# A change to a kernel

A Trainium2 kernel in Tile. Each change is traced through the code before it is run; then its result is given, and at the end why.

## The inputs

From the reference program:

~~~python
kernel_name = 'mk_adaln_d1_jaxref_r4_b07c2d'
_drawn_inputs = setup_inputs
def setup_inputs(seed: int=0):
    np.random.seed(seed)
    _w = jnp.asarray
    def _L0_attn_setup():
        import jax, jax.numpy as jnp
        import numpy as np
        B, P, D = (8, 256, 256)
        H, N = (16, 64)
        key = jax.random.key(seed)
        k1, k2, k3 = jax.random.split(key, 3)
        inputs = jax.random.normal(k1, (B, P, D), dtype=jnp.float32)
        w_qkv = jax.random.normal(k2, (H, 3, D, N), dtype=jnp.float32) * 0.05
        w_o = jax.random.normal(k3, (N * H, D), dtype=jnp.float32) * 0.05
        return {'inputs': inputs, 'w_qkv': w_qkv, 'w_o': w_o}
    _L0_attn_in = _L0_attn_setup()
    def _L0_ffn_setup():
        import jax, jax.numpy as jnp
        import numpy as np
        B, S, HID, DFF, E, K = (4, 512, 256, 1024, 8, 512)
        key = jax.random.key(seed)
        ks = jax.random.split(key, 4)
        sc_h = 1.0 / np.sqrt(HID)
        sc_f = 1.0 / np.sqrt(DFF)
        return {'x': jax.random.normal(ks[0], (B, S, HID), jnp.float32), 'router_w': jax.random.normal(ks[1], (HID, E), jnp.float32) * sc_h, 'router_b': jnp.zeros((E,), jnp.float32), 'w1': jax.random.normal(ks[2], (E, HID, DFF), jnp.float32) * sc_h, 'b1': jnp.zeros((E, DFF), jnp.float32), 'w2': jax.random.normal(ks[3], (E, DFF, HID), jnp.float32) * sc_f, 'b2': jnp.zeros((E, HID), jnp.float32)}
    _L0_ffn_in = _L0_ffn_setup()
    _L0_c = _w((lambda *s: np.random.randn(*s).astype(np.float32) * 0.05)(8, 256))
    _L0_wmod = _w((lambda *s: np.random.randn(*s).astype(np.float32) * 0.05)(256, 6 * 256) * 256 ** (-0.5))
    _d = {'L0_attn_inputs': _L0_attn_in['inputs'], 'L0_attn_w_qkv': _L0_attn_in['w_qkv'], 'L0_attn_w_o': _L0_attn_in['w_o'], 'L0_ffn_router_w': _L0_ffn_in['router_w'], 'L0_ffn_router_b': _L0_ffn_in['router_b'], 'L0_ffn_w1': _L0_ffn_in['w1'], 'L0_ffn_b1': _L0_ffn_in['b1'], 'L0_ffn_w2': _L0_ffn_in['w2'], 'L0_ffn_b2': _L0_ffn_in['b2'], 'L0_c': _L0_c, 'L0_wmod': _L0_wmod}
    _x0 = _d['L0_attn_inputs']
    _d['L0_attn_inputs'] = jax.random.normal(jax.random.fold_in(jax.random.key(seed), 1), (8, 1024, 256), dtype=_x0.dtype)
    del _x0
    return _d
def setup_inputs(seed=0):
    import zlib
    import numpy as np
    out = dict(_drawn_inputs(seed))
    spreads = {'L0_ffn_router_b': (0.0, 2.0), 'L0_ffn_b1': (0.0, 2.0), 'L0_ffn_b2': (0.0, 2.0)}
    factors = {'L0_attn_w_qkv': 3.036, 'L0_attn_w_o': 3.014}
    for name, (base, spread) in spreads.items():
        noise = np.random.default_rng([zlib.crc32(name.encode()), seed]).standard_normal(out[name].shape)
        drawn = base * np.exp(spread * noise) if base else spread * noise
        out[name] = jnp.asarray(drawn.astype(out[name].dtype))
    for name, factor in factors.items():
        out[name] = (out[name] * factor).astype(out[name].dtype)
    return out
~~~

## The kernel

This version passes the check below. Parts that the changes do not touch are left out, as marked.

~~~python
from contextlib import ExitStack
import concourse.bass as bass
import concourse.tile as tile
from concourse import mybir
from concourse._compat import with_exitstack
from concourse.masks import make_identity, make_upper_triangular
F32 = mybir.dt.float32
BF16 = mybir.dt.bfloat16
I32 = mybir.dt.int32
AF = mybir.ActivationFunctionType
ALU = mybir.AluOpType
AX = mybir.AxisListType
PSUM = bass.MemoryType.PSUM
DRAM = bass.MemoryType.DRAM
P = 128
EPS = 1e-5
@with_exitstack
def adaln_block(
    ctx: ExitStack,
    tc: tile.TileContext,
    x: bass.AP,
    w_qkv: bass.AP,
    w_o: bass.AP,
    router_w: bass.AP,
    router_b: bass.AP,
    w1: bass.AP,
    b1: bass.AP,
    w2: bass.AP,
    b2: bass.AP,
    c: bass.AP,
    wmod: bass.AP,
    out: bass.AP,
):
    nc = tc.nc
    B, S, D = x.shape
    H, _, _, N = w_qkv.shape
    E, _, F = w1.shape
    K = 512
    KC = D // P
# ... lines 40 to 46 stand in the diff
    scale = 1.0 / N**0.5
    const = ctx.enter_context(tc.tile_pool(name="const", bufs=1))
    dram = ctx.enter_context(tc.tile_pool(name="dram", bufs=1, space=DRAM))
    ident = const.tile([P, P], F32, name="ident")
    make_identity(nc, ident)
    ones = const.tile([P, P], F32, name="ones")
    nc.gpsimd.memset(ones, 1.0)
    mhalf = const.tile([P, 1], F32, name="mhalf")
# ... lines 55 to 62 stand in the diff
    modT = const.tile([P, 2 * KC, B], F32, name="modT")
    mod_d = dram.tile([B, 3 * D], F32, name="mod_d")
    gb_d = dram.tile([B, D], F32, name="gb_d")
    rows_d = dram.tile([B * S, ROW], F32, name="rows_d")
    with tc.tile_pool(name="setup", bufs=1) as sp, tc.tile_pool(
        name="setup_ps", bufs=2, space=PSUM
    ) as spp:
        wm = sp.tile([P, KC, 6 * D], F32, name="wm")
        nc.sync.dma_start(wm, wmod.rearrange("(k p) m -> p k m", p=P))
        c_sb = sp.tile([B, D], F32, name="c_sb")
        nc.scalar.dma_start(c_sb, c)
        sig = sp.tile([B, D], F32, name="sig")
        nc.scalar.activation(sig, c_sb, AF.Exp, scale=-1.0)
        nc.vector.tensor_scalar_add(sig, sig, 1.0)
        nc.vector.reciprocal(sig, sig)
        silu = sp.tile([B, D], F32, name="silu")
        nc.vector.tensor_mul(silu, c_sb, sig)
        sT = sp.tile([P, KC, B], F32, name="sT")
        for k in range(KC):
            pt = spp.tile([P, B], F32, tag="small", name=f"pt{k}")
            nc.tensor.transpose(pt, silu[:, k * P : (k + 1) * P], ident[:B, :B])
            nc.vector.tensor_copy(sT[:, k, :], pt)
        for m in range(2 * KC):
            pm = spp.tile([P, B], F32, tag="small", name=f"pm{m}")
            for k in range(KC):
                nc.tensor.matmul(
                    pm, wm[:, k, m * P : (m + 1) * P], sT[:, k, :],
                    start=(k == 0), stop=(k == KC - 1),
                )
            nc.vector.tensor_scalar_add(modT[:, m, :], pm, 1.0 if m >= KC else 0.0)
        mrow = sp.tile([B, 4 * D], F32, name="mrow")
        for h in range(2):
            pr = spp.tile([B, 2 * D], F32, tag="row", name=f"pr{h}")
            for k in range(KC):
                nc.tensor.matmul(
                    pr, sT[:, k, :], wm[:, k, (2 + 2 * h) * D : (4 + 2 * h) * D],
                    start=(k == 0), stop=(k == KC - 1),
                )
            nc.vector.tensor_copy(mrow[:, 2 * h * D : (2 * h + 2) * D], pr)
        nc.vector.tensor_scalar_add(mrow[:, 2 * D : 3 * D], mrow[:, 2 * D : 3 * D], 1.0)
        for i in (0, 3):
            g = mrow[:, i * D : (i + 1) * D]
            sign = sp.tile([B, D], F32, name=f"sign{i}")
            nc.vector.tensor_scalar(sign, g, 0.0, 2.0, op0=ALU.is_ge, op1=ALU.mult)
            size = sp.tile([B, D], F32, name=f"size{i}")
            nc.vector.scalar_tensor_tensor(size, g, -1.0, g, op0=ALU.mult, op1=ALU.max)
            nc.vector.tensor_scalar_max(size, size, 0.25)
# ... lines 110 to 336 stand in the diff
        w1_sb = wts.tile([P, KC, F], F32, tag="w1", name=f"w1_{e}")
        nc.sync.dma_start(w1_sb, w1[e].rearrange("(k p) f -> p k f", p=P))
        w2_sb = wts.tile([P, FC, D], F32, tag="w2", name=f"w2_{e}")
        nc.scalar.dma_start(w2_sb, w2[e].rearrange("(f p) d -> p f d", p=P))
        b2_sb = wts.tile([1, D], F32, tag="b2", name=f"b2_{e}")
        nc.sync.dma_start(b2_sb, b2[e : e + 1, :])
        ex_w[e] = w1_sb, w2_sb, b2_sb
    load_expert(0)
    load_expert(1)
    rt = ctx.enter_context(tc.tile_pool(name="route", bufs=1))
    lo = rt.tile([P, E, NTT], F32, name="lo")
    ids = rt.tile([P, E, NTT, 2 * KT], BF16, name="ids")
    iota_lo = rt.tile([P, P], F32, name="iota_lo")
    with tc.tile_pool(name="search", bufs=2) as se, tc.tile_pool(
        name="pos", bufs=1
    ) as po_, tc.tile_pool(name="se_ps", bufs=2, space=PSUM) as sps, tc.tile_pool(
        name="pos_ps", bufs=1, space=PSUM
    ) as pps:
        iota_i = po_.tile([P, P], I32, name="iota_i")
        nc.gpsimd.iota(iota_i, pattern=[[1, P]], base=0, channel_multiplier=0)
        nc.vector.tensor_copy(iota_lo, iota_i)
        part_i = po_.tile([P, 1], I32, name="part_i")
        nc.gpsimd.iota(part_i, pattern=[[0, 1]], base=0, channel_multiplier=1)
        part = po_.tile([P, 1], F32, name="part")
        nc.vector.tensor_copy(part, part_i)
        tile_i = po_.tile([P, E, NTT], I32, name="tile_i")
        nc.gpsimd.iota(tile_i, pattern=[[0, E], [1, NTT]], base=0, channel_multiplier=0)
        tile_no = po_.tile([P, E, NTT], F32, name="tile_no")
        nc.vector.tensor_copy(tile_no, tile_i)
        before = po_.tile([P, P], F32, name="before")
        make_upper_triangular(nc, before, 1.0, diag=False)
        thr = po_.tile([P, E], I32, name="thr")
        nc.vector.memset(thr, 0)
        for bit in range(29, -1, -1):
            cand = se.tile([P, E], I32, tag="cand", name=f"cand{bit}")
            nc.vector.tensor_scalar(cand, thr, 1 << bit, None, op0=ALU.bitwise_or)
            above = se.tile([P, E, NTT], F32, tag="above", name=f"above{bit}")
            nc.vector.tensor_tensor(
                above, scores,
                cand.bitcast(F32).unsqueeze(2).to_broadcast([P, E, NTT]), ALU.is_ge,
            )
            cnt = se.tile([P, E], F32, tag="cnt", name=f"cnt{bit}")
            nc.vector.tensor_reduce(cnt, above, AX.X, ALU.add)
            pc = sps.tile([P, E], F32, tag="pc", name=f"pc{bit}")
            nc.tensor.matmul(pc, ones, cnt, start=True, stop=True)
            keep = se.tile([P, E], I32, tag="keep", name=f"keep{bit}")
            nc.vector.tensor_scalar(
                keep, pc, float(K), float(1 << bit), op0=ALU.is_ge, op1=ALU.mult
            )
            nc.vector.tensor_tensor(thr, thr, keep, ALU.bitwise_or)
        thr_b = thr.bitcast(F32).unsqueeze(2).to_broadcast([P, E, NTT])
        mask = po_.tile([P, 2, E, NTT], F32, name="mask")
        gt, eq = mask[:, 0], mask[:, 1]
        nc.vector.tensor_tensor(gt, scores, thr_b, ALU.is_gt)
        nc.vector.tensor_tensor(eq, scores, thr_b, ALU.is_equal)
        p_in = pps.tile([P, 2, E * NTT], F32, name="p_in")
        p_tot = pps.tile([P, 2, E * NTT], F32, name="p_tot")
        for i in range(2):
            m = mask[:, i].rearrange("p e t -> p (e t)")
            nc.tensor.matmul(p_tot[:, i, :], ones, m, start=True, stop=True)
            nc.tensor.matmul(p_in[:, i, :], before, m, start=True, stop=True)
        run = po_.tile([P, 2 * E, NTT], F32, name="run0")
        tot = p_tot.rearrange("p i (e t) -> p (i e) t", t=NTT)
        nc.vector.tensor_copy(run, tot)
        step = 1
        while step < NTT:
            nxt = po_.tile([P, 2 * E, NTT], F32, name=f"run{step}", tag=f"run{step.bit_length() % 2}")
            nc.vector.tensor_copy(nxt[:, :, :step], run[:, :, :step])
            nc.vector.tensor_add(nxt[:, :, step:], run[:, :, step:], run[:, :, : NTT - step])
            run, step = nxt, 2 * step
        pos = po_.tile([P, 2 * E, NTT], F32, name="pos")
        nc.vector.tensor_sub(pos, run, tot)
        nc.vector.tensor_add(
            pos, pos, p_in.rearrange("p i (e t) -> p (i e) t", t=NTT)
        )
        n_gt = run[:, :E, NTT - 1 :].to_broadcast([P, E, NTT])
        nc.vector.tensor_add(pos[:, E:], pos[:, E:], n_gt)
        slot = po_.tile([P, E, NTT], F32, name="slot")
        far = po_.tile([P, E, NTT], F32, name="far")
        nc.vector.tensor_add(far, gt, eq)
        nc.vector.tensor_scalar(far, far, -16384.0, 16384.0, op0=ALU.mult, op1=ALU.add)
        nc.vector.tensor_mul(slot, pos[:, :E], gt)
        nc.vector.tensor_add(slot, slot, far)
        nc.vector.tensor_mul(far, pos[:, E:], eq)
        nc.vector.tensor_add(slot, slot, far)
        hi = po_.tile([P, E, NTT], F32, name="hi")
        nc.vector.tensor_single_scalar(hi, slot, float(P), op=ALU.is_ge)
        for i in range(2, KT):
            nc.vector.scalar_tensor_tensor(
                hi, slot, float(i * P), hi, op0=ALU.is_ge, op1=ALU.add
            )
        nc.vector.scalar_tensor_tensor(lo, hi, -float(P), slot, op0=ALU.mult, op1=ALU.add)
        for i in range(KT):
            nc.vector.scalar_tensor_tensor(
                ids[:, :, :, i], hi, float(i), tile_no, op0=ALU.is_equal, op1=ALU.mult
            )
            nc.vector.tensor_scalar(
                ids[:, :, :, KT + i], hi, float(i), part, op0=ALU.is_equal, op1=ALU.mult
            )
    G = 16
    ew = ctx.enter_context(tc.tile_pool(name="ework", bufs=2))
    ps_ids = ctx.enter_context(tc.tile_pool(name="ps_ids", bufs=1, space=PSUM))
    ps_x = ctx.enter_context(tc.tile_pool(name="ps_x", bufs=2, space=PSUM))
    ps_h = ctx.enter_context(tc.tile_pool(name="ps_h", bufs=3, space=PSUM))
    ps_o = ctx.enter_context(tc.tile_pool(name="ps_o", bufs=2, space=PSUM))
    out_rows = out.rearrange("b s d -> (b s) d")
    chosen = {}
    def choose(e):
        pi = ps_ids.tile([P, 2 * KT], F32, tag="pi", name=f"pi{e}")
        for g in range(NTT // G):
            hot = ew.tile([P, G, P], BF16, tag="hot", name=f"hot{e}_{g}")
            nc.vector.tensor_tensor(
                hot,
                iota_lo.unsqueeze(1).to_broadcast([P, G, P]),
                lo[:, e, g * G : (g + 1) * G].unsqueeze(2).to_broadcast([P, G, P]),
# ... lines 452 to 459 left out
        parts = ew.tile([P, 2 * KT], F32, tag="parts", name=f"parts{e}")
        nc.vector.tensor_copy(parts, pi)
        tok = ew.tile([P, KT], I32, tag="tok", name=f"tok{e}")
        nc.vector.scalar_tensor_tensor(
            tok, parts[:, :KT], float(P), parts[:, KT:], op0=ALU.mult, op1=ALU.add
        )
        bat = ew.tile([P, KT], I32, tag="bat", name=f"bat{e}")
        nc.vector.tensor_single_scalar(
            bat, tok, S.bit_length() - 1, op=ALU.arith_shift_right
        )
        rows, gbs = [], []
        for j in range(KT):
            row = ew.tile([P, ROW], F32, tag=f"row{j}", name=f"erow{e}_{j}")
            nc.gpsimd.indirect_dma_start(
                out=row, out_offset=None, in_=rows_d,
                in_offset=bass.IndirectOffsetOnAxis(ap=tok[:, j : j + 1], axis=0),
            )
            gb = ew.tile([P, D], F32, tag=f"gb{j}", name=f"gb{e}_{j}")
# ... lines 478 to 481 left out
            rows.append(row)
            gbs.append(gb)
        chosen[e] = tok, rows, gbs
    def expert(e):
        tok, rows, gbs = chosen.pop(e)
        w1_sb, w2_sb, b2_sb = ex_w.pop(e)
        xT = ew.tile([P, KC, K], F32, tag="xT", name=f"xT{e}")
        for k in range(KC):
            px = ps_x.tile([P, K], F32, tag="px", name=f"px{e}_{k}")
            for j in range(KT):
                nc.tensor.transpose(
                    px[:, j * P : (j + 1) * P], rows[j][:, k * P : (k + 1) * P], ident
# ... lines 494 to 496 left out
        for f in range(FC):
            ph = ps_h.tile([P, K], F32, tag="ph", name=f"ph{e}_{f}")
            for k in range(KC):
                nc.tensor.matmul(
                    ph, w1_sb[:, k, f * P : (f + 1) * P], xT[:, k, :],
                    start=(k == 0), stop=(k == KC - 1),
                )
            nc.scalar.activation(h1[:, f, :], ph, AF.Relu, bias=b1_sb[:, e, f : f + 1])
        for j in range(KT):
            po = ps_o.tile([P, D], F32, tag="po", name=f"peo{e}_{j}")
            for f in range(FC):
                nc.tensor.matmul(
                    po, h1[:, f, j * P : (j + 1) * P], w2_sb[:, f, :],
                    start=(f == 0), stop=False,
                )
            nc.tensor.matmul(po, ones[:1, :], b2_sb, start=False, stop=True)
            eo = ew.tile([P, D], F32, tag="eo", name=f"eo{e}_{j}", bufs=4)
            nc.vector.scalar_tensor_tensor(
                eo, po, rows[j][:, D + e : D + e + 1], gbs[j], op0=ALU.mult, op1=ALU.mult
            )
            nc.gpsimd.indirect_dma_start(
                out=out_rows,
                out_offset=bass.IndirectOffsetOnAxis(ap=tok[:, j : j + 1], axis=0),
                in_=eo, in_offset=None, compute_op=ALU.add,
            )
    choose(0)
    for e in range(E):
        if e + 1 < E:
            choose(e + 1)
        expert(e)
        if e + 2 < E:
# ... lines 528 to 533 left out
def kernel(**inputs):
# ... lines 535 to 540 left out
    arrays, args = {}, []
    for name in _INS:
        a = _np.ascontiguousarray(inputs[name])
        arrays[f"in_{name}_dram"] = a
        args.append(nc.dram_tensor(f"in_{name}_dram", a.shape, _mybir.dt.from_np(a.dtype), kind="ExternalInput").ap())
    for i, (shape, dtype) in enumerate(_OUTS):
        dt = _mybir.dt.from_np(_np.dtype(dtype))
        args.append(nc.dram_tensor(f"out_{i}_dram", shape, dt, kind="ExternalOutput").ap())
    with _tile.TileContext(nc) as tc:
        adaln_block(tc, *args)
# ... lines 551 to 553 left out
~~~

## The check

Each version is built for the chip and then run in the instruction-level simulator with its race detector on. The run must end, and the outputs must be finite and agree with the reference within bounds. A version can fail by a data race, a semaphore race, a deadlock, NaN or inf, wrong values, a read of memory that it has not written, or a refusal by the build. The simulator fills memory that was never written with NaN and refuses most reads of bytes that still belong to an earlier tile. Tile gives a tile its slot at its first write; tiles of one tag take their slots in the order in which the code first writes them, while other ready work may be reordered; a deadlock over slots is found when the kernel is built. The race detector takes semaphore waits and drains, with what follows from them, as order. Queue order serves between TensorE's matmuls and transposes, except in the row-tile case below; on another engine it does not order a compute instruction's write after an earlier compute instruction's read, whatever the distance. It also counts as data races, when nothing orders them, two engines on one PSUM bank and 32-partition quadrant, reads included; two matmuls from different row tiles of one tiling mode into one bank and quadrant; and two Pool instructions in which different Q7 cores both read or both write the same 16 partitions, the cores being counted from each operand's start partition. A wait on an engine's compute instruction covers its earlier compute instructions. Most reads of SBUF or PSUM bytes last written under another tensor's name are refused, padding included.

## Change 1, to the kernel above

~~~diff
--- before.py
+++ after.py
@@ -40,7 +40,7 @@
     NT = S // P
     NTT = B * NT
     NP = H // 2
-    QB = 256
+    QB = 512
     FC = F // P
     KT = K // P
     ROW = D + E
@@ -55,8 +55,14 @@
     nc.gpsimd.memset(mhalf, -0.5)
     rw = const.tile([P, KC, E], F32, name="rw")
     nc.sync.dma_start(rw, router_w.rearrange("(k p) e -> p k e", p=P))
-    rb = const.tile([1, E], F32, name="rb")
-    nc.sync.dma_start(rb, router_b.rearrange("(o e) -> o e", o=1))
+    rb = const.tile([P, E], F32, name="rb")
+    nc.sync.dma_start(rb, router_b.rearrange("(o e) -> o e", o=1).to_broadcast([P, E]))
+    ident_b = const.tile([P, P], BF16, name="ident_b")
+    nc.vector.tensor_copy(ident_b, ident)
+    three = const.tile([P, P], BF16, name="three")
+    nc.vector.memset(three, 0.0)
+    for j in range(2):
+        nc.vector.memset(three[j * N : j * N + 3, :], 1.0)
     b1_sb = const.tile([P, E, FC], F32, name="b1_sb")
     nc.sync.dma_start(b1_sb, b1.rearrange("e (f p) -> p e f", p=P))
     scores = const.tile([P, E, NTT], F32, name="scores")
@@ -110,227 +116,395 @@
             nc.vector.scalar_tensor_tensor(g, sign, -1.0, size, op0=ALU.add, op1=ALU.mult)
         nc.sync.dma_start(mod_d, mrow[:, : 3 * D])
         nc.sync.dma_start(gb_d, mrow[:, 3 * D :])
-    def rstd_of(pool, mv, name):
-        ve = pool.tile([P, 1], F32, tag="ve", name=f"ve_{name}")
-        nc.gpsimd.tensor_scalar(ve, mv[:, 1:2], EPS, 1.0, op0=ALU.add, op1=ALU.mult)
-        rs = pool.tile([P, 1], F32, tag="rs", name=f"rs_{name}")
-        nc.gpsimd.tensor_tensor(rs, ve, mhalf, ALU.pow)
+    def rstd_of(pool, mv, n, name):
+        ve = pool.tile([P, n], F32, tag="ve", name=f"ve_{name}")
+        nc.gpsimd.tensor_scalar(ve, mv[:, :, 1], EPS, 1.0, op0=ALU.add, op1=ALU.mult)
+        rs = pool.tile([P, n], F32, tag="rs", name=f"rs_{name}")
+        nc.gpsimd.tensor_tensor(rs, ve, mhalf[:, :1].to_broadcast([P, n]), ALU.pow)
         return rs
-    def normed(pool, src, name):
-        st = pool.tile([P, nc.vector.BN_STATS_DIM], F32, tag="st", name=f"st_{name}")
-        nc.vector.bn_stats(st, src)
-        mv = pool.tile([P, nc.vector.BN_AGGR_DIM], F32, tag="mv", name=f"mv_{name}")
-        nc.vector.bn_aggr(mv, st)
-        rs = rstd_of(pool, mv, name)
-        xn = pool.tile([P, D], F32, tag="xn", name=f"xn_{name}")
+    def stats_of(pool, src, n, name):
+        mv = pool.tile([P, n, nc.vector.BN_AGGR_DIM], F32, tag="mv", name=f"mv_{name}")
+        for i in range(n):
+            st = pool.tile([P, nc.vector.BN_STATS_DIM], F32, tag="st", name=f"st_{name}_{i}")
+            nc.vector.bn_stats(st, src[:, i, :])
+            nc.vector.bn_aggr(mv[:, i, :], st)
+        return mv
+    NSU = B * NP * 2
+    LEAD = 5
+    attn = ExitStack()
+    wp = attn.enter_context(tc.tile_pool(name="wts", bufs=1))
+    work = attn.enter_context(tc.tile_pool(name="work", bufs=2))
+    small = attn.enter_context(tc.tile_pool(name="small", bufs=4))
+    ps_s = attn.enter_context(tc.tile_pool(name="ps_s", bufs=3, space=PSUM))
+    ps_av = attn.enter_context(tc.tile_pool(name="ps_av", bufs=1, space=PSUM))
+    ps_m = attn.enter_context(tc.tile_pool(name="ps_m", bufs=1, space=PSUM))
+    wq = wp.tile([P, KC, 3, H, N], F32, name="wq")
+    wo = wp.tile([P, NP, D], F32, name="wo")
+    parts_of = [wp.tile([P, 4, 2, N], BF16, name=f"parts{i}") for i in range(2)]
+    for t in parts_of:
+        nc.vector.memset(t, 0.0)
+    for a in (2, 1, 0):
+        for k in range(KC):
+            nc.scalar.dma_start(
+                wq[:, k, a],
+                w_qkv[:, a, k * P : (k + 1) * P, :].rearrange("h p n -> p h n"),
+            )
+    nc.scalar.dma_start(wo, w_o.rearrange("(i p) d -> p i d", p=P))
+    hTs, mods, qks, vs, oTs = {}, {}, {}, {}, {}
+    maxima, rows_of, probs, sums, avs = {}, {}, {}, {}, {}
+    steps = {}
+    def at(g, where, f, *args):
+        steps.setdefault((g, where), []).append((f, args))
+    def run(g, where):
+        for f, args in steps.pop((g, where), ()):
+            f(*args)
+    ln_x = {}
+    def ln_load(b, t):
+        ln_x[b, t] = small.tile([P, 2, D], F32, tag="lnx", name=f"lnx{b}_{t}", bufs=3)
+        nc.sync.dma_start(
+            ln_x[b, t], x[b, 2 * t * P : (2 * t + 2) * P, :].rearrange("(i p) d -> p i d", p=P)
+        )
+    def ln_stats(b, t):
+        xt = ln_x[b, t]
+        mv = stats_of(small, xt, 2, f"a{b}_{t}")
+        rs = rstd_of(small, mv, 2, f"a{b}_{t}")
+        ln_x[b, t] = xt, mv, rs
+    def ln_norm(b, t):
+        xt, mv, rs = ln_x[b, t]
+        for i in range(2):
+            nc.vector.tensor_scalar(
+                xt[:, i, :], xt[:, i, :], mv[:, i, 0:1], rs[:, i : i + 1],
+                op0=ALU.subtract, op1=ALU.mult,
+            )
+    def ln_out(b, t):
+        if t == 0:
+            hTs[b] = work.tile([P, KC, S], F32, tag="hT", name=f"hT{b}")
+        xt = ln_x.pop((b, t))[0]
+        pt = ps_m.tile([P, KC, 2 * P], F32, tag="mm", name=f"ptx{b}_{t}")
+        for k in range(KC):
+            for i in range(2):
+                for m in range(2):
+                    c0 = k * P + m * N
+                    nc.tensor.matmul(
+                        pt[m * N : (m + 1) * N, k, i * P : (i + 1) * P],
+                        xt[:, i, c0 : c0 + N], ident, start=True, stop=True,
+                    )
+        for k in range(KC):
+            nc.vector.tensor_scalar(
+                hTs[b][:, k, 2 * t * P : (2 * t + 2) * P], pt[:, k, :],
+                modT[:, KC + k, b : b + 1], modT[:, k, b : b + 1],
+                op0=ALU.mult, op1=ALU.add,
+            )
+    def ln_task(b, t, g):
+        at(g - 3, "load", ln_load, b, t)
+        at(g - 1, "pre", ln_stats, b, t)
+        at(g, "pre", ln_norm, b, t)
+        at(g, "m2", ln_out, b, t)
+    def qk_task(b, p, i):
+        a, half = (1, i) if i < 2 else (0, i - 2)
+        if half == 0:
+            qks[b, p, a] = work.tile([P, S], F32, tag="qk"[a], name=f"qk{a}_{b}_{p}")
+        pq = ps_m.tile([P, 512], F32, tag="mm", name=f"pq{b}_{p}_{i}")
+        sl = slice(half * 512, half * 512 + 512)
+        for k in range(KC):
+            for m in range(2):
+                nc.tensor.matmul(
+                    pq[m * N : (m + 1) * N, :], wq[:, k, a, 2 * p + m, :], hTs[b][:, k, sl],
+                    start=(k == 0), stop=(k == KC - 1),
+                )
+        if a == 0:
+            nc.scalar.mul(qks[b, p, a][:, sl], pq, scale)
+        else:
+            nc.scalar.copy(qks[b, p, a][:, sl], pq)
+    def v_task(b, g, t):
+        if t == 0:
+            vs[b, g] = work.tile([P, NT, 4 * N], F32, tag="v", name=f"v{b}_{g}")
+        pv = ps_m.tile([P, 2, 4 * N], F32, tag="mm", name=f"pv{b}_{g}_{t}")
+        for i in range(2):
+            for k in range(KC):
+                for m in range(2):
+                    t0 = (2 * t + i) * P + m * N
+                    nc.tensor.matmul(
+                        pv[m * N : (m + 1) * N, i, :], hTs[b][:, k, t0 : t0 + N],
+                        wq[:, k, 2, 4 * g : 4 * g + 4, :],
+                        start=(k == 0), stop=(k == KC - 1),
+                    )
+        nc.scalar.copy(vs[b, g][:, 2 * t : 2 * t + 2, :], pv)
+    def unit(u):
+        return u // (2 * NP), u // 2 % NP, u % 2
+    def max_mm(u, t, half):
+        b, p, h = unit(u)
+        qt, kt = qks[b, p, 0], qks[b, p, 1]
+        ps = ps_s.tile([P, 2, 512], F32, tag="s", name=f"sm{u}_{t}_{half}")
+        for j in range(2):
+            r = slice(j * N, (j + 1) * N)
+            q0 = h * QB + t * P
+            nc.tensor.matmul(
+                ps[:, j, :], qt[r, q0 : q0 + P], kt[r, half * 512 : half * 512 + 512],
+                start=True, stop=True,
+            )
+        return ps
+    def max_of(u, t, half, ps):
+        if t == 0 and half == 0:
+            maxima[u] = small.tile([P, 4, 2, 2], F32, tag="nmp", name=f"nmp{u}")
+        nc.vector.tensor_reduce(maxima[u][:, t, half, :], ps, AX.X, ALU.max, negate=True)
+    def split_max(u):
+        nmp = maxima.pop(u)
+        nm = small.tile([P, 4, 2], F32, tag="nm", name=f"nm{u}")
+        nc.vector.tensor_tensor(nm, nmp[:, :, 0, :], nmp[:, :, 1, :], ALU.min)
+        part = [parts_of[u % 2][:, :, :, i] for i in range(3)]
+        rest = small.tile([P, 4, 2], F32, tag="rest", name=f"rest{u}")
+        nc.vector.tensor_copy(part[0], nm)
+        nc.vector.tensor_sub(rest, nm, part[0])
+        nc.vector.tensor_copy(part[1], rest)
+        nc.vector.tensor_sub(part[2], rest, part[1])
+    def max_rows(u):
+        pn = ps_m.tile([P, QB], BF16, tag="mm", name=f"pn{u}")
+        for t in range(4):
+            for j in range(2):
+                nc.tensor.transpose(
+                    pn[j * N : (j + 1) * N, t * P : (t + 1) * P],
+                    parts_of[u % 2][:, t, j, :], ident_b,
+                )
+        rows_of[u] = work.tile([P, QB], BF16, tag="nr", name=f"nr{u}")
+        nc.scalar.copy(rows_of[u], pn)
+    def exp_mm(u, c):
+        b, p, h = unit(u)
+        qt, kt = qks[b, p, 0], qks[b, p, 1]
+        ps = ps_s.tile([P, 2, QB], F32, tag="s", name=f"se{u}_{c}")
+        rs = [slice(j * N, (j + 1) * N) for j in range(2)]
+        for j, r in enumerate(rs):
+            nc.tensor.matmul(
+                ps[:, j, :], kt[r, c * P : (c + 1) * P], qt[r, h * QB : (h + 1) * QB],
+                start=True, stop=False,
+            )
+        for j, r in enumerate(rs):
+            nc.tensor.matmul(
+                ps[:, j, :], three[r, :], rows_of[u][r, :], start=False, stop=True
+            )
+        return ps
+    def exp_of(u, c, ps):
+        probs[u, c] = work.tile([P, 2, QB], F32, tag="p", name=f"p{u}_{c}", bufs=8)
+        nc.scalar.activation(probs[u, c], ps, AF.Exp)
+    def values_mm(u, c):
+        b, p, h = unit(u)
+        if c == 0:
+            avs[u] = ps_av.tile([P, QB], F32, tag="av", name=f"av{u}")
+        v, pT = vs[b, p // 2], probs[u, c]
+        for j in range(2):
+            hh = 2 * (p % 2) + j
+            nc.tensor.matmul(
+                avs[u][j * N : (j + 1) * N, :], v[:, c, hh * N : (hh + 1) * N], pT[:, j, :],
+                start=(c == 0), stop=(c == NT - 1),
+            )
+    def values_out(u):
+        b, p, h = unit(u)
+        if h == 0:
+            oTs[b, p] = work.tile([P, S], F32, tag="oT", name=f"oT{b}_{p}", bufs=10)
+        nc.scalar.copy(oTs[b, p][:, h * QB : (h + 1) * QB], avs.pop(u))
+    def add_up(u, i):
+        pts = [probs.pop((u, 2 * i + k)) for k in range(2)]
+        if i % 2 == 0:
+            acc = work.tile([P, 2, QB], F32, tag="acc", name=f"acc{u}_{i}", bufs=3)
+            nc.gpsimd.tensor_tensor(acc, pts[0], pts[1], ALU.add)
+            sums.setdefault(u, []).append(acc)
+        else:
+            acc = sums[u][-1]
+            for pt in pts:
+                nc.gpsimd.tensor_tensor(acc, acc, pt, ALU.add)
+    den_d, rden_d = {}, {}
+    def den_out(u):
+        b, p, h = unit(u)
+        pd = ps_m.tile([P, QB], F32, tag="mm", name=f"pd{u}")
+        for i, acc in enumerate(sums.pop(u)):
+            for j in range(2):
+                nc.tensor.matmul(
+                    pd[j * N : (j + 1) * N, :], ones[:, :N], acc[:, j, :],
+                    start=(i == 0), stop=(i == 1),
+                )
+        den = small.tile([P, QB], F32, tag="den", name=f"den{u}", bufs=2)
+        nc.scalar.copy(den, pd)
+        if h == 0:
+            den_d[b, p] = dram.tile([2, S], F32, name=f"den_d{b}_{p}")
+        nc.sync.dma_start(den_d[b, p][:, h * QB : (h + 1) * QB], den[::N, :])
+    dens = {}
+    def den_load(b, p):
+        dens[b, p] = small.tile([P, 2 * S // P], F32, tag="dq", name=f"dq{b}_{p}", bufs=2)
+        nc.sync.dma_start(
+            dens[b, p], den_d.pop((b, p)).rearrange("j s -> (j s)").rearrange("(p c) -> p c", p=P)
+        )
+    def den_inv(b, p):
+        nc.vector.reciprocal(dens[b, p], dens[b, p])
+        rd = dram.tile([2, S], F32, name=f"rden_d{b}_{p}")
+        nc.sync.dma_start(
+            rd.rearrange("j s -> (j s)").rearrange("(p c) -> p c", p=P), dens.pop((b, p))
+        )
+        rden_d[b, p] = rd
+    def den_spread(b, p):
+        dens[b, p] = work.tile([P, S], F32, tag="rb", name=f"rb{b}_{p}", bufs=1)
+        rd = rden_d.pop((b, p))
+        for j in range(2):
+            nc.sync.dma_start(
+                dens[b, p][j * N : (j + 1) * N, :], rd[j : j + 1, :].to_broadcast([N, S])
+            )
+    def den_mul(b, p):
+        nc.vector.tensor_mul(oTs[b, p], oTs[b, p], dens.pop((b, p)))
+    o_x, o_h = {}, {}
+    def out_load(b, t):
+        if t == 0:
+            mods[b] = work.tile([P, 3, D], F32, tag="mod", name=f"mod{b}", bufs=1)
+            nc.sync.dma_start(
+                mods[b].rearrange("p m d -> p (m d)"),
+                mod_d[b : b + 1, :].to_broadcast([P, 3 * D]),
+            )
+        o_x[b, t] = small.tile([P, 1, D], F32, tag="ox", name=f"ox{b}_{t}", bufs=4)
+        nc.sync.dma_start(o_x[b, t][:, 0, :], x[b, t * P : (t + 1) * P, :])
+    def out_proj(pool, b, t):
+        n = f"{b}_{t}"
+        po = pool.tile([P, D], F32, tag="mm", name=f"po{n}")
+        for p in range(NP):
+            for m in range(2):
+                t0 = t * P + m * N
+                nc.tensor.matmul(
+                    po[m * N : (m + 1) * N, :], oTs[b, p][:, t0 : t0 + N], wo[:, p, :],
+                    start=(p == 0), stop=(p == NP - 1),
+                )
+        x1 = o_x[b, t]
+        tmp = small.tile([P, D], F32, tag="at", name=f"at{n}", bufs=2)
+        nc.vector.tensor_mul(tmp, po, mods[b][:, 0, :])
+        nc.vector.tensor_add(x1[:, 0, :], x1[:, 0, :], tmp)
+        nc.sync.dma_start(out[b, t * P : (t + 1) * P, :], x1[:, 0, :])
+        mv = stats_of(small, x1, 1, f"b{n}")
+        o_h[b, t] = mv, rstd_of(small, mv, 1, f"b{n}")
+    def out_norm(b, t):
+        n = f"{b}_{t}"
+        mv, rs = o_h[b, t]
+        x1 = o_x.pop((b, t))[:, 0, :]
+        row = small.tile([P, ROW], F32, tag="row", name=f"row{n}", bufs=8)
+        h2 = row[:, :D]
         nc.vector.tensor_scalar(
-            xn, src, mv[:, 0:1], rs, op0=ALU.subtract, op1=ALU.mult
+            h2, x1, mv[:, 0, 0:1], rs, op0=ALU.subtract, op1=ALU.mult
         )
-        return xn
-    with tc.tile_pool(name="wts", bufs=1) as wp, tc.tile_pool(
-        name="work", bufs=2
-    ) as work, tc.tile_pool(name="small", bufs=4) as small, tc.tile_pool(
-        name="ps_s", bufs=2, space=PSUM
-    ) as ps_s, tc.tile_pool(name="ps_t", bufs=2, space=PSUM) as ps_t, tc.tile_pool(
-        name="ps_1", bufs=1, space=PSUM
-    ) as ps_1:
-        wq = wp.tile([P, KC, 3, H, N], F32, name="wq")
-        wo = wp.tile([P, NP, D], F32, name="wo")
-        xs, hTs, mods = {}, {}, {}
-        def load_batch(b):
-            xs[b] = work.tile([P, NT, D], F32, tag="x", name=f"x{b}")
-            nc.sync.dma_start(xs[b], x[b].rearrange("(t p) d -> p t d", p=P))
-        load_batch(0)
-        for a in range(3):
+        nc.gpsimd.tensor_mul(h2, h2, mods[b][:, 2, :])
+        nc.gpsimd.tensor_add(h2, h2, mods[b][:, 1, :])
+        o_h[b, t] = row
+    def out_turn(pool, b, t):
+        n = f"{b}_{t}"
+        pt = pool.tile([P, 2, KC, P], F32, tag="mm", name=f"pth{n}")
+        for i in range(2):
+            h2 = o_h[b, t + i]
             for k in range(KC):
-                nc.sync.dma_start(
-                    wq[:, k, a],
-                    w_qkv[:, a, k * P : (k + 1) * P, :].rearrange("h p n -> p h n"),
-                )
-        nc.sync.dma_start(wo, w_o.rearrange("(i p) d -> p i d", p=P))
-        def ln_task(b, t):
-            if t == 0:
-                hTs[b] = work.tile([P, KC, S], F32, tag="hT", name=f"hT{b}")
-            xn = normed(small, xs[b][:, t, :], f"a{b}_{t}")
-            pt = ps_1.tile([P, KC, P], F32, tag="mm", name=f"ptx{b}_{t}")
-            for k in range(KC):
-                nc.tensor.transpose(pt[:, k, :], xn[:, k * P : (k + 1) * P], ident)
-            for k in range(KC):
-                nc.vector.tensor_scalar(
-                    hTs[b][:, k, t * P : (t + 1) * P], pt[:, k, :],
-                    modT[:, KC + k, b : b + 1], modT[:, k, b : b + 1],
-                    op0=ALU.mult, op1=ALU.add,
-                )
-        qks, vs = {}, {}
-        def qk_task(b, p, i):
-            a, half = divmod(i, 2)
-            if half == 0:
-                qks[b, p, a] = work.tile([P, S], F32, tag="qk"[a], name=f"qk{a}_{b}_{p}")
-            pq = ps_1.tile([P, 512], F32, tag="mm", name=f"pq{b}_{p}_{i}")
-            sl = slice(half * 512, half * 512 + 512)
-            for k in range(KC):
-                nc.tensor.matmul(
-                    pq, wq[:, k, a, 2 * p : 2 * p + 2, :], hTs[b][:, k, sl],
-                    start=(k == 0), stop=(k == KC - 1),
-                )
-            if a == 0:
-                nc.scalar.mul(qks[b, p, a][:, sl], pq, scale)
-            else:
-                nc.scalar.copy(qks[b, p, a][:, sl], pq)
-        def v_task(b, g, t):
-            if t == 0:
-                vs[b, g] = work.tile([P, NT, 4 * N], F32, tag="v", name=f"v{b}_{g}")
-            pv = ps_1.tile([P, 4 * N], F32, tag="mm", name=f"pv{b}_{g}_{t}")
-            for k in range(KC):
-                nc.tensor.matmul(
-                    pv, hTs[b][:, k, t * P : (t + 1) * P], wq[:, k, 2, 4 * g : 4 * g + 4, :],
-                    start=(k == 0), stop=(k == KC - 1),
-                )
-            nc.vector.tensor_copy(vs[b, g][:, t, :], pv)
-        units = [(b, p, q) for b in range(B) for p in range(NP) for q in range(NT)]
-        probs, pTs, oTs = {}, {}, {}
-        def scores_of(u):
-            b, p, q = units[u]
-            qt, kt = qks[b, p, 0], qks[b, p, 1]
-            pss = [
-                ps_s.tile([P, S], F32, tag="s", name=f"s{u}_{j}") for j in range(2)
-            ]
-            for half in range(S // 512):
-                for j in range(2):
-                    r = slice(j * N, (j + 1) * N)
-                    sl = slice(half * 512, half * 512 + 512)
+                for m in range(2):
+                    c0 = k * P + m * N
                     nc.tensor.matmul(
-                        pss[j][:, sl], qt[r, q * P : (q + 1) * P], kt[r, sl],
+                        pt[m * N : (m + 1) * N, i, k, :], h2[:, c0 : c0 + N], ident,
                         start=True, stop=True,
                     )
-            for j in range(2):
-                nm = small.tile([P, 1], F32, tag="nm", name=f"nm{u}_{j}")
-                nc.vector.tensor_reduce(nm, pss[j], AX.X, ALU.max, negate=True)
-                pr = work.tile([P, S], F32, tag="p", name=f"p{u}_{j}", bufs=4)
-                den = small.tile([P, 1], F32, tag="den", name=f"den{u}_{j}")
-                nc.scalar.activation(pr, pss[j], AF.Exp, bias=nm, accum_out=den)
-                rden = small.tile([P, 1], F32, tag="rden", name=f"rden{u}_{j}")
-                nc.vector.reciprocal(rden, den)
-                nc.gpsimd.tensor_scalar(pr, pr, rden, 1.0, op0=ALU.mult, op1=ALU.mult)
-                probs[u, j] = pr
-        def transposed(u):
-            b, p, q = units[u]
-            blk, col = divmod(q * P, QB)
-            for j in range(2):
-                if col == 0:
-                    pTs[b, p, blk, j] = work.tile(
-                        [P, NT, QB], F32, tag="pT", name=f"pT{u}_{j}", bufs=4
+        h2T = small.tile([P, 2, KC, P], F32, tag="h2T", name=f"h2T{n}", bufs=1)
+        nc.scalar.copy(h2T, pt)
+        o_x[b, t] = h2T
+    def out_route(pool, b, t):
+        n = f"{b}_{t}"
+        h2T = o_x.pop((b, t))
+        pl = pool.tile([P, 2, E], F32, tag="mm", name=f"pl{n}")
+        for i in range(2):
+            for k in range(KC):
+                for m in range(2):
+                    nc.tensor.matmul(
+                        pl[m * N : (m + 1) * N, i, :], h2T[:, i, k, m * N : (m + 1) * N],
+                        rw[:, k, :], start=(k == 0), stop=(k == KC - 1),
                     )
-                pT, pr = pTs[b, p, blk, j], probs.pop((u, j))
-                for g in range(NT // 4):
-                    pt = ps_t.tile([P, 4, P], F32, tag="t", name=f"t{u}_{j}_{g}")
-                    for i in range(4):
-                        kc = 4 * g + i
-                        nc.tensor.transpose(pt[:, i, :], pr[:, kc * P : (kc + 1) * P], ident)
-                    dst = pT[:, 4 * g : 4 * g + 4, col : col + P]
-                    if g % 2 == 0:
-                        nc.vector.tensor_copy(dst, pt)
-                    else:
-                        nc.scalar.copy(dst, pt)
-        def values_of(u):
-            b, p, q = units[u]
-            blk = q * P // QB
-            if blk == 0:
-                oTs[b, p] = work.tile([P, S], F32, tag="oT", name=f"oT{b}_{p}", bufs=10)
-            pa = ps_1.tile([P, QB], F32, tag="av", name=f"av{u}")
-            pT = [pTs.pop((b, p, blk, j)) for j in range(2)]
-            v = vs[b, p // 2]
-            for kc in range(NT):
-                for j in range(2):
-                    h = 2 * (p % 2) + j
-                    nc.tensor.matmul(
-                        pa[j * N : (j + 1) * N, :], v[:, kc, h * N : (h + 1) * N],
-                        pT[j][:, kc, :],
-                        start=(kc == 0), stop=(kc == NT - 1),
-                    )
-            nc.vector.tensor_copy(oTs[b, p][:, blk * QB : (blk + 1) * QB], pa)
-        def out_task(b, t):
-            if t == 0:
-                mods[b] = work.tile([P, 3, D], F32, tag="mod", name=f"mod{b}")
-                nc.sync.dma_start(
-                    mods[b].rearrange("p m d -> p (m d)"),
-                    mod_d[b : b + 1, :].to_broadcast([P, 3 * D]),
-                )
-            ga, sb, cb = (mods[b][:, i, :] for i in range(3))
-            tt, n = b * NT + t, f"{b}_{t}"
-            po = ps_1.tile([P, D], F32, tag="mm", name=f"po{n}")
-            for p in range(NP):
-                nc.tensor.matmul(
-                    po, oTs[b, p][:, t * P : (t + 1) * P], wo[:, p, :],
-                    start=(p == 0), stop=(p == NP - 1),
-                )
-            x1 = xs[b][:, t, :]
-            at = small.tile([P, D], F32, tag="at", name=f"at{n}", bufs=2)
-            nc.vector.tensor_mul(at, po, ga)
-            nc.vector.tensor_add(x1, x1, at)
-            nc.sync.dma_start(out[b, t * P : (t + 1) * P, :], x1)
-            xn = normed(small, x1, f"b{n}")
-            row = small.tile([P, ROW], F32, tag="row", name=f"row{n}", bufs=2)
-            h2 = row[:, :D]
-            nc.gpsimd.tensor_mul(h2, xn, cb)
-            nc.gpsimd.tensor_add(h2, h2, sb)
-            pt = ps_1.tile([P, KC, P], F32, tag="mm", name=f"pth{n}")
-            for k in range(KC):
-                nc.tensor.transpose(pt[:, k, :], h2[:, k * P : (k + 1) * P], ident)
-            h2T = small.tile([P, KC, P], F32, tag="h2T", name=f"h2T{n}", bufs=2)
-            nc.scalar.copy(h2T, pt)
-            pl = ps_1.tile([P, E], F32, tag="mm", name=f"pl{n}")
-            for k in range(KC):
-                nc.tensor.matmul(pl, h2T[:, k, :], rw[:, k, :], start=(k == 0), stop=False)
-            nc.tensor.matmul(pl, ones[:1, :], rb, start=False, stop=True)
-            nm = small.tile([P, 1], F32, tag="rnm", name=f"rnm{n}")
-            nc.vector.tensor_reduce(nm, pl, AX.X, ALU.max, negate=True)
-            ex = small.tile([P, E], F32, tag="ex", name=f"ex{n}")
-            den = small.tile([P, 1], F32, tag="rden2", name=f"rd{n}")
-            nc.scalar.activation(ex, pl, AF.Exp, bias=nm, accum_out=den)
-            nc.vector.reciprocal(den, den)
-            nc.vector.tensor_scalar_mul(row[:, D:], ex, den)
-            nc.gpsimd.tensor_copy(scores[:, :, tt], row[:, D:])
-            nc.sync.dma_start(rows_d[tt * P : (tt + 1) * P, :], row)
-        tasks = {}
-        def at_unit(u, f, *args):
-            tasks.setdefault(u, []).append((f, args))
-        for b in range(B):
-            for p in range(NP):
-                u0 = (b * NP + p) * NT
-                nb, np_ = (b, p + 1) if p + 1 < NP else (b + 1, 0)
-                if nb < B:
-                    for i in range(4):
-                        at_unit(u0 + 2 * i, qk_task, nb, np_, i)
-                vb, vg = (b, p // 2 + 1) if p // 2 + 1 < NP // 2 else (b + 1, 0)
-                if vb < B:
-                    for i in range(4):
-                        at_unit(u0 + 2 * i + 1, v_task, vb, vg, 4 * (p % 2) + i)
-                if b + 1 < B and p in (3, 4):
-                    for i in range(4):
-                        at_unit(u0 + 2 * i + 1, ln_task, b + 1, 4 * (p - 3) + i)
-            if b:
-                for t in range(NT):
-                    at_unit(b * NP * NT + 2 + t, out_task, b - 1, t)
-            if b + 1 < B:
-                at_unit(b * NP * NT + 2 * NT, load_batch, b + 1)
-        for t in range(NT):
-            ln_task(0, t)
-        for i in range(4):
-            qk_task(0, 0, i)
-        for t in range(NT):
-            v_task(0, 0, t)
-        for u in range(len(units) + 2):
-            if u < len(units):
-                scores_of(u)
-            for f, args in tasks.get(u, ()):
-                f(*args)
-            if u >= 2 and (units[u - 2][2] + 1) * P % QB == 0:
-                values_of(u - 2)
-            if 1 <= u <= len(units):
-                transposed(u - 1)
-        for t in range(NT):
-            out_task(B - 1, t)
+        lg = small.tile([P, 2, E], F32, tag="lg", name=f"lg{n}")
+        nc.vector.tensor_add(lg, pl, rb.unsqueeze(1).to_broadcast([P, 2, E]))
+        nm = small.tile([P, 2], F32, tag="rnm", name=f"rnm{n}")
+        nc.vector.tensor_reduce(nm, lg, AX.X, ALU.max, negate=True)
+        ex = small.tile([P, 2, E], F32, tag="ex", name=f"ex{n}")
+        for i in range(2):
+            nc.scalar.activation(ex[:, i, :], lg[:, i, :], AF.Exp, bias=nm[:, i : i + 1])
+        o_x[b, t] = ex
+    def out_score(b, t):
+        n, tt = f"{b}_{t}", b * NT + t
+        ex = o_x.pop((b, t))
+        den = small.tile([P, 2], F32, tag="rden2", name=f"rd{n}")
+        nc.vector.tensor_reduce(den, ex, AX.X, ALU.add)
+        nc.vector.reciprocal(den, den)
+        for i in range(2):
+            row = o_h.pop((b, t + i))
+            nc.vector.tensor_scalar_mul(row[:, D:], ex[:, i, :], den[:, i : i + 1])
+            nc.gpsimd.tensor_copy(scores[:, :, tt + i], row[:, D:])
+            nc.sync.dma_start(rows_d[(tt + i) * P : (tt + i + 1) * P, :], row)
+    taken = set()
+    def free_slot(g):
+        while g in taken or g % 8 in (2, 6):
+            g += 1
+        taken.add(g)
+        return g
+    for t in range(NT // 2):
+        ln_task(0, t, -20 + t)
+    for b in range(B):
+        for p in range(NP):
+            P0 = 8 * (b * NP + p)
+            for i, g in enumerate((-8, -7, -6, -2)):
+                at(P0 + g, "m1", qk_task, b, p, i)
+            if p % 2 == 0:
+                for t, g in enumerate((-12, -11, -4, -3)):
+                    at(P0 + g, "m1", v_task, b, p // 2, t)
+            at(P0 + 11, "load", den_load, b, p)
+            at(P0 + 12, "pre", den_inv, b, p)
+            at(P0 + 13, "load", den_spread, b, p)
+            at(P0 + 14, "pre", den_mul, b, p)
+        if b + 1 < B:
+            g0 = 64 * (b + 1) + 7
+            last = {}
+            for t in range(NT):
+                g = free_slot(g0)
+                last[t] = g
+                at(g - 3, "load", out_load, b, t)
+                at(g, "m2", out_proj, ps_m, b, t)
+                at(g + 1, "pre", out_norm, b, t)
+            for t in range(0, NT, 2):
+                g = free_slot(last[t + 1] + 3)
+                at(g, "m2", out_turn, ps_m, b, t)
+                g = free_slot(g + 1)
+                at(g, "m2", out_route, ps_m, b, t)
+                at(g + 1, "pre", out_score, b, t)
+            for t in range(NT // 2):
+                ln_task(b + 1, t, free_slot(64 * b + 20 if b == 0 else 64 * b + 32))
+    for u in range(NSU):
+        at(4 * u - 1, "m1", max_rows, u)
+        at(4 * u + 6, "m2", den_out, u)
+    with tc.manual_schedule():
+        for g in range(-24, 4 * NSU + 8):
+            u, gm = divmod(g, 4)
+            w, wm = divmod(g + LEAD, 4)
+            run(g, "load")
+            run(g, "pre")
+            for i in range(2):
+                if 0 <= u < NSU:
+                    exp_of(u, 2 * gm + i, exp_mm(u, 2 * gm + i))
+                if 0 <= w < NSU:
+                    max_of(w, wm, i, max_mm(w, wm, i))
+            if 0 <= w < NSU and wm == 3:
+                split_max(w)
+            u1, gm1 = divmod(g - 1, 4)
+            run(g, "m1")
+            if 0 <= u1 < NSU:
+                for i in range(2):
+                    values_mm(u1, 2 * gm1 + i)
+                if gm1 == 3:
+                    values_out(u1)
+                add_up(u1, gm1)
+            run(g, "m2")
+    assert not steps, sorted(steps)
+    for t in range(NT):
+        out_load(B - 1, t)
+        out_proj(ps_m, B - 1, t)
+        out_norm(B - 1, t)
+        if t % 2:
+            out_turn(ps_m, B - 1, t - 1)
+            out_route(ps_m, B - 1, t - 1)
+            out_score(B - 1, t - 1)
+    attn.close()
     wts = ctx.enter_context(tc.tile_pool(name="ewts", bufs=2))
     ex_w = {}
     def load_expert(e):
~~~

### Trace

1. The hunks, in order.
- `QB = 512`: a unit is now half of S, with `NSU` = 8·8·2 = 128 units.
- Constants: `rb` becomes [P, E] by a broadcast DMA; `ident_b` and `three` are new BF16 tiles.
- Helpers: `rstd_of` and `stats_of` take n columns.
- Attention: PSUM pools `ps_s` (3 bufs), `ps_av` (1) and `ps_m` (1). The score is computed twice, once for the maximum and once transposed for exp, with the maximum added by a matmul of three BF16 parts. Denominators go by `ones` matmuls, DRAM and a broadcast. A step table runs under `tc.manual_schedule()`.
- Tail: the last batch's output follows, then `attn.close()`.

2. PSUM space. `ps_s` tiles are [P,2,512] F32 = 4096 B = 2 banks, times 3 = 6. `ps_av` is 2048 B, one bank. The largest "mm" tile (`pt` [P,2,256] F32) is 2048 B, one bank. The total is 8 of 8 banks, which fits because the setup pool closed earlier.

3. SBUF space, in bytes per partition with 32-byte padding.
- const: 512+512+32+64+32+256+256+256+2048+128 = 4096.
- wts: 24576+8192+2·1024 = 34816.
- work: hT 16384, q 8192, k 8192, v 16384, nr 2048, p 32768, oT 40960, acc 12288, rb 4096, mod 3072 = 144384.
- small: lnx 6144, den 4096, ox 4096, at 2048, row 8448, h2T 2048 = 26880. The little tags mv, st, ve, rs, nm, rest, dq, rnm, rden2 take 128 each, and nmp, lg, ex 256 each, which is 1920. Together 28800.
The sum is 212096. The Trainium skill's SBUF page gives about 208 KiB usable. It fits with about 700 B to spare.

4. Do row tiles collide in PSUM? `max_mm` and `exp_mm` take rows 0-63 for j=0 and 64-127 for j=1. The output `ps[:, j, :]` is 2048 B per j, so each row tile has its own bank. `three[r, :]` with `rows_of[u][r, :]` keeps row tile j on bank j. Every other matmul in the loop contracts over all 128 rows. No pair meets.

5. Do accumulation groups clear each other? The PSUM page says `first_mm` clears a bank on the written quadrants.
- `pq`, `avs` and `pd` interleave two groups, but on partitions 0-63 and 64-127, so on different quadrants.
- `pv` and `pl` have i=0 and i=1 in the same bank and quadrants, yet the k loop of i=0 ends before i=1 starts.
- `ptx` and `pth` are single matmuls with nothing to accumulate.
Closed.

6. Is the added maximum right? `max_of` writes negated row maxima per query for [t, half, j]; ALU.min over the halves gives -max. `split_max` makes three BF16 parts in columns 0-2 of 64, the others zero from `nc.vector.memset(t, 0.0)`. The transposes put query t·128+q on the free axis and the parts on rows j·64+0..2; all of `pn` is written. `three` is 1 on exactly rows j·64..j·64+2, so all 128 keys get the sum. The PSUM output dtype equals the input dtype, and runs of 128 elements are even and aligned, as the page's rule on 2-byte transposes wants. Mixing an fp32 start and a BF16 stop is one fp32 accumulation in PSUM.

7. Producers before consumers. For a pair at P0 = 8·idx, k halves come at P0-8 and P0-7, q half 0 at P0-6, and its maximum starts at P0-5. q half 1 comes at P0-2, and the second unit's maximum starts at P0-1. `max_rows` is at 4u-1 and exp begins at 4u. v tasks end at P0-3; values start at P0+1. Batch 0 normalises at -20..-17, before v at -12. Batch 1 takes steps 20,21,23,24; batch 2 takes 96,97,99,100, before its v at 116. Closed.

8. The denominators. `den_out` for the odd unit falls at P0+10, `den_load` at P0+11, `den_inv` at P0+12, `den_spread` at P0+13, `den_mul` at P0+14. The last pair has P0=504, so `den_mul` runs at 518, inside `range(-24, 520)`. For p=7 of batch b it is 64(b+1)+6, one step before `out_proj` at +7. `den[::N, :]` reads partitions 0 and 64 by dim 0 of a DMA, both written by `nc.scalar.copy(den, pd)`. [2,1024] read as [128,16] is the same linear order both ways.

9. Slot lifetimes at their worst.
- acc (3): made at 4u+1, 4u+3, 4u+5, then 4u+7; the first is read last at 4u+6.
- oT (10): the third tile of the next batch is first written at 64(b+1)+20; the readers end at +16.
- ox (4): loads 68,69,70,72,73,74,76,77; releases 72,73,74,76 in "pre". The fifth load, at 73, follows 72.
- h2T (1): turns 81,84,87,89, routes 83,85,88,91. Each route precedes the next turn.
- v: first write P0-12, old tile last read at P0-16. q and k: P0-6 and P0-8 against P0-9.
- av: read out at 4u+4, next written at 4u+5.
- p (8): at most four live.

10. lnx (3) in batch 0 stands out. Loads are at -23,-22,-21,-20, and the fourth needs the first slot, whose last reader `ln_out(0,0)` is in "m2" of -20, after the "load" of -20. Does that close a cycle? The fourth load sits on the SP queue. Beyond setup work, `ln_out(0,0)` needs `ln_norm(0,0)`, hence the first load and VectorE and Pool work, none of which waits for the fourth load. Engine by engine there is no cycle; SP is merely held. Only a strict order over all engines would make it a deadlock, and how `tc.manual_schedule()` treats this is not printed. Later batches do not have it: 97 follows 96.

11. The output path. `out_norm` pops `o_x[b, t]` before `out_turn` stores `h2T` under that key, and `out_turn` finds both `row` tiles in `o_h`, since in the step table it comes at least two steps after the second `out_norm`, and for the last batch it is called right after it. `rb` broadcast and added replaces the former bias matmul, the same value. `row` is full at its DMA: D columns by `out_norm`, E by `out_score`. `free_slot` gives distinct steps, and every registered step lies inside the range, so `assert not steps` holds.

12. Engine legality. Pool operands (`acc`, `probs`, `h2`, `ve`) are all SBUF and start at partition 0, so the cores line up. VectorE takes one PSUM input each time (`lg` from `pl`, `tmp` from `po`). The memset of `three` at 64 starts on a quadrant. `run` is a function until the loop ends and only then is rebound as a tile.

13. Weighing. No wrong value, missing write or bank conflict follows from the printed lines. The riskiest new access is the row-tiled pair into `ps[:, j, :]`, closed by the 2048 B stride per j. What remains is the early lnx load, which per-engine order resolves, and the thin SBUF margin. The forecast is a pass.

Verdict before the run: it passes the check (chance of passing: 71 in 100).

### Result

The version passed the check. It also gave the right result on a Trainium2 chip.

## Why change 1 passed

A near version deadlocked:

~~~text
DeadlockException: Deadlock detected!
Tile oT1_2_4380 (needed by I-4381, InstTensorCopy from kernel.py::304) is waiting for a slot of tag 'oT' of pool 'work' (bufs=10); all of that tag's slots are held by oT0_0_599, oT0_1_934, oT0_2_1304, oT0_3_1718, oT0_4_2058, oT0_5_2397, oT0_6_2737, oT0_7_3076, oT1_0_3420, oT1_1_3866.
Tile pv1_2_1_4420 (needed by I-4421, InstMatmult from kernel.py::227) is waiting for a slot of tag 'mm' of pool 'ps_m' (bufs=1); all of that tag's slots are held by pth0_2_4384.
If the tiles on a line above must be live at the same time, raise bufs= for their tag or give some of them another tag.
  line 723, in kernel: with _tile.TileContext(nc) as tc:
~~~

From that version to this one:

~~~diff
--- before.py
+++ after.py
@@ -458,5 +458,5 @@
             last = {}
             for t in range(NT):
-                g = free_slot(g0 if t == 0 else last[t - 1] + 2)
+                g = free_slot(g0)
                 last[t] = g
                 at(g - 3, "load", out_load, b, t)
~~~

The easiest break is the `oT` tag: ten slots, eight held by a finished batch until its last `out_proj`. In the passing version `free_slot(g0)` packs batch 0's eight projections into steps 71, 72, 73, 75, 76, 77, 79, 80. `oT1_2` is first written in `values_out` at step 84, so batch 0's eight tiles have had their last reader by then.

The near version spaced them with `last[t - 1] + 2`: 71, 73, 75, 77, 79, 81, 83, 85. Step 84 then needs an eleventh tile while all ten are held; the message lists exactly `oT0_0` to `oT0_7`, `oT1_0`, `oT1_1`. The last reader, `out_proj` for t=7, comes at step 85.

The second line fits: `pth0_2` is turned at 84 and likely cannot leave PSUM, because its `nc.scalar.copy(h2T, pt)` follows the blocked ScalarE copy of `values_out`. `pv1_2_1`, at step 85 "m1", then waits for the only `mm` slot, ahead of the `out_proj` in "m2" of that step.

The deciding rule comes from the code's schedule and the message: a tag's slots must be released by work that does not itself wait, on its own engine or through another tag, behind the write that needs them. The early lnx load keeps this rule although it is placed before its release.

The trace in hindsight. Step 9 decided it: the third tile is "first written at 64(b+1)+20" and "the readers end at +16", that is 84 against 80 for batch 0. The near run broke exactly this margin. Step 10 left a doubt about the early fourth lnx load, since `tc.manual_schedule()` is not printed; the pass shows that this wait is not a deadlock in this version. The thin space margin recounts to 212096 of about 212,800 B, and the build accepted it.

To carry over. When a hand-placed schedule spreads the consumers of a batch's tiles, compare the step of the last reader with the step at which the next tile of that tag exceeds `bufs`, and check which copies queue behind the blocked one.
